# A change to a kernel

A Trainium2 kernel in raw Bass. Each change is traced through the code before it is run; then its result is given, and at the end why.

## The inputs

The reference program's inputs, by name, type and shape:

~~~text
x: float32 [8, 512, 512]
ctx_768: float32 [8, 512, 384]
L0_xattn_Wv: float32 [256, 512]
L0_xattn_bv: float32 [256]
L0_xattn_Wt: float32 [256, 384]
L0_xattn_bt: float32 [256]
L0_ffn_w1: float32 [2048, 512]
L0_ffn_conv_w: float32 [2048, 1, 3]
L0_ffn_conv_b: float32 [2048]
L0_ffn_w2: float32 [512, 2048]
L1_xattn_w_q: float32 [512, 512]
L1_xattn_b_q: float32 [512]
L1_xattn_w_k: float32 [384, 512]
L1_xattn_b_k: float32 [512]
L1_xattn_w_v: float32 [384, 512]
L1_xattn_b_v: float32 [512]
L1_xattn_w_o: float32 [512, 512]
L1_xattn_b_o: float32 [512]
L1_ffn_W_r: float32 [512, 512]
L1_ffn_W_k: float32 [512, 512]
L1_ffn_W_v: float32 [512, 512]
L1_ffn_mu_r: float32 [512]
L1_ffn_mu_k: float32 [512]
~~~

## The kernel

This version passes the check below. Parts that the changes do not touch are left out, as marked.

~~~python
from contextlib import ExitStack
import numpy as np
import concourse.bass as bass
from concourse import mybir
F32 = mybir.dt.float32
F16 = mybir.dt.float16
BF16 = mybir.dt.bfloat16
ALU = mybir.AluOpType
ACT = mybir.ActivationFunctionType
AX = mybir.AxisListType
P = 128
B, S, D = 8, 512, 512
DC, H0, F = 384, 256, 2048
NH, DH = 16, 32
TT = S // P
KD, KC, KH, KF = D // P, DC // P, H0 // P, F // P
NG = 4
# ... lines 18 to 20 left out
WS = 64.0
MROW = 3 * DH
MS = 64.0
class Tally:
    def __init__(self, sem, per, by=1, credited=None):
        self.sem, self.per, self.by = sem, per, by
        if credited is not None:
            credited.append(self)
    def count(self, b, k):
        return b * (self.per * self.by) + k * self.by + 1
    def wait(self, eng, b, k):
        n = self.count(b, k)
        if isinstance(n, int) and n <= 1:
            return
        eng.wait_ge(self.sem, n)
        if not isinstance(n, int) and eng.engine in (mybir.EngineType.Pool, mybir.EngineType.DVE, mybir.EngineType.SP):
            eng.nop(nofuse=True)
def program(nc, x_d, ctx_d, wv_d, bv_d, wt_d, bt_d, w1_d, cw_d, cb_d, w2_d,
            wq_d, bq_d, wk_d, bk_d, wvv_d, bvv_d, wo_d, bo_d, wr_d, wkk_d, wvo_d, mur_d, muk_d, out_d):
    with ExitStack() as ctx:
        X = ctx.enter_context(nc.sbuf_tensor("X", [P, B * TT * D], F32))
        ident = ctx.enter_context(nc.sbuf_tensor("ident", [P, P], F32))
        ones = ctx.enter_context(nc.sbuf_tensor("ones", [P, P], F32))
        mhalf = ctx.enter_context(nc.sbuf_tensor("mhalf", [P, TT], F32))
        banks = [ctx.enter_context(nc.psum_tensor(f"bank{i}", [P, 512], F32)) for i in range(8)]
        def tile(b, q):
            return X[:, bass.ds(b * (TT * D) + q * D, D)]
        wsum = ctx.enter_context(nc.sbuf_tensor("wsum", [P, 2 * B], F32))
        env = dict(nc=nc, wsum=wsum, X=X, ident=ident, ones=ones, mhalf=mhalf, banks=banks, tile=tile)
        with ExitStack() as ffn:
# ... lines 51 to 64 stand in the diff
    s_st, s_mv, s_ve, s_rstd, s_z, s_T = (tally(n, per) for n, per in
                                          (("st", TT), ("mv", TT), ("ve", 1), ("rstd", 1), ("z", TT), ("T", KD)))
    def stats(e, b, q):
# ... lines 68 to 70 left out
    def moments(e, b):
# ... lines 72 to 74 left out
    def normalise(e, b, tiles=range(TT)):
# ... lines 76 to 92 left out
    def chunk(e, b, c, bank, src=None):
# ... lines 94 to 96 left out
    def tensor(e, b, T, free, ready=None, src=None):
# ... lines 98 to 104 left out
def load_split(items, s_raw, s_hi, s_lo):
    def sync(e, which=range(len(items))):
        for n in which:
            src, stage, hi, lo = items[n]
            e.dma_start(stage.rearrange("p (c n) -> p c n", n=src.shape[2]), src).then_inc(s_raw[n], 16)
    def scalar(e, which=range(len(items))):
        for n in which:
            src, stage, hi, lo = items[n]
            e.wait_ge(s_raw[n], 16)
            e.activation(hi, stage, ACT.Copy, scale=WS).then_inc(s_hi, 1)
    def vector(e, which=range(len(items))):
        for n in which:
            src, stage, hi, lo = items[n]
            e.wait_ge(s_hi, n + 1)
            e.scalar_tensor_tensor(lo, stage, WS, hi, ALU.mult, ALU.subtract).then_inc(s_lo, 1)
    return sync, scalar, vector
# ... lines 121 to 123 left out
def cosine_attention(env, x_d, ctx_d, wv_d, bv_d, wt_d, bt_d, raw, w1_d, w2_d):
    nc, X, tile, banks, ident, ones = (env[k] for k in ("nc", "X", "tile", "banks", "ident", "ones"))
    with ExitStack() as ctx:
        sb = lambda n, shape, dt=F32: ctx.enter_context(nc.sbuf_tensor("a_" + n, shape, dt))
        sem = lambda n: ctx.enter_context(nc.semaphore("a_" + n))
        a = dict(st=sb("st", [P, TT, 6]), mv=sb("mv", [P, TT, 2]), ve=sb("ve", [P, TT]), rstd=sb("rstd", [P, TT]),
                 z=sb("z", [P, TT, D]))
        zh, zl = sb("zh", [P, KD, S], F16), sb("zl", [P, KD, S], F16)
        cf, ch, cl = sb("cf", [P, KC, S]), sb("ch", [P, KC, S], F16), sb("cl", [P, KC, S], F16)
        wvh, wvl = sb("wvh", [P, KD * H0], F16), sb("wvl", [P, KD * H0], F16)
# ... lines 134 to 141 left out
        T, PB, NT, NV, DB = banks[0:2] + banks[6:8], banks[2:4], banks[4], banks[5], banks[6:8] + banks[2:4]
        credited = []
        tally = lambda n, per, by=1: Tally(sem(n), per, by, credited)
        s_x, s_cf = tally("x", 1, 16), tally("cf", 1, 16)
        s_hi, s_lo, s_bias, s_const, s_ws = (sem(n) for n in ("hi", "lo", "bias", "const", "ws"))
        s_raw, s_next = [sem(f"raw{i}") for i in range(2)], [sem(f"next{i}") for i in range(2)]
        s_zh, s_zl = tally("zh", KD), tally("zl", KD)
# ... lines 149 to 155 left out
        stats, moments, normalise, ln_p, chunk, ln_t, s_T, s_z, s_rstd = norm_tools(env, a, sem, tally, s_x, parts=True)
        stage = pf[:, :, :].rearrange("p m s -> p (m s)")
        ws, wa, wvec = load_split([
# ... lines 159 to 184 left out
        def _(e):
# ... lines 186 to 200 left out
            def add(b):
# ... lines 202 to 212 left out
            def step(b, last):
                split(b, 0)
                split(b, 1)
                if not last:
                    ln_p(e, b + 1)
                    centre(b + 1)
                split(b, 2)
                split(b, 3)
                if not last:
                    context(b + 1)
                add(b)
            steps(e, step)
        @block.scalar
        def _(e):
            def high(b, c):
                s_proj.wait(e, b, 0)
                s_T.wait(e, b, c + 1)
                e.activation(zh[:, c, :], T[c][:, :], ACT.Copy).then_inc(s_zh.sem, 1)
# ... lines 231 to 269 left out
            def step(b, last):
                for i in range(2 * KH):
                    project(b, i)
                root_t(b)
                if not last:
                    context(b + 1)
                    normalised(b + 1, 0)
                    normalised(b + 1, 1)
                root_v(b)
                if not last:
                    normalised(b + 1, 2)
                    normalised(b + 1, 3)
                    for c in range(KD):
                        high(b + 1, c)
# ... lines 284 to 319 left out
            def step(b, last):
                if not last:
                    tokens(b + 1)
                weights(b)
                reciprocals(b)
                weight(b, 0)
                weight(b, 1)
                weigh(b, 0)
                weigh(b, 1)
                weight(b, 2)
                weight(b, 3)
                weigh(b, 2)
                weigh(b, 3)
                if not last:
                    for c in range(KD):
                        low(b + 1, c)
            steps(e, step)
        @block.tensor
        def _(e):
            e.wait_ge(s_const, 4)
            def project(b, i):
# ... lines 341 to 350 left out
                k, wh, wl, ih, il = (KD, wvh, wvl, zh, zl) if v else (KC, wth, wtl, ch, cl)
# ... lines 352 to 381 left out
            def transposed(b, c, prev=None):
                if c == 0:
                    s_z.wait(e, b, TT)
                if prev is not None and c < 2:
                    s_zl.wait(e, prev, c + 1)
                if prev is not None and c >= 2:
                    s_y.wait(e, prev, c - 1)
                chunk(e, b, c, T[c])
# ... lines 390 to 392 left out
            def step(b, last):
                for i in range(2 * KH):
                    project(b, i)
                norms_t(b)
                norms_v(b, (0, 1))
                dots(b, 0)
                norms_v(b, (2, 3))
                for q in range(1, TT):
                    dots(b, q)
                if not last:
                    for c in range(KD):
                        transposed(b + 1, c, b)
            steps(e, step)
def ternary_ffn(env, raw, w1_d, cw_d, cb_d, w2_d):
    nc, X, tile, banks, ident, ones = (env[k] for k in ("nc", "X", "tile", "banks", "ident", "ones"))
    with ExitStack() as ctx:
        sb = lambda n, shape, dt=F32: ctx.enter_context(nc.sbuf_tensor("f_" + n, shape, dt))
        sem = lambda n: ctx.enter_context(nc.semaphore("f_" + n))
        credited = []
        tally = lambda n, per, by=1: Tally(sem(n), per, by, credited)
# ... lines 413 to 417 left out
        NG, NQ = 8, 8
# ... lines 419 to 421 left out
        others = w2raw[:, NQ * S:].rearrange("p (j s i) -> p j s i", s=S, i=2)
        zhs, zls = sb("zh", [P, 2, KD, S], F16), sb("zl", [P, 2, KD, S], F16)
        zh = lambda odd, c: zhs[:, odd, c, :]
        zl = lambda odd, c: zls[:, odd, c, :]
# ... lines 426 to 429 left out
        part, top = sb("part", [P, S]), sb("top", [P, S])
# ... lines 431 to 436 left out
        GROUPS = ((0, NG), (NG, 14), (14, KF))
# ... lines 438 to 446 left out
        s_wd, s_ws, s_wp, s_wm, s_wt, s_wq, s_c = (sem(n) for n in ("wd", "ws", "wp", "wm", "wt", "wq", "c"))
        s_zh, s_zl = tally("zh", KD), tally("zl", KD)
# ... lines 449 to 455 left out
        s_l2, s_res = tally("l2", KF + TT - 1), tally("res", TT)
        s_tm = sem("tm")
        stats, moments, normalise, ln_p, chunk, ln_t, s_T, s_z, s_rstd = norm_tools(env, a, sem, tally, parts=True)
# ... lines 459 to 514 left out
            def step(b, odd, has_a, has_c, ahead, ahead2):
                for j in range(KF):
                    if has_c:
                        for r in in_step(lambda r: SCALED[r] - KF, j):
                            scaled(b - 2, odd, r)
                    if has_a:
                        for r in in_step(lambda r: SCALED[r], j):
                            scaled(b - 1, 1 - odd, r)
                    if ahead2 and j == 9:
                        ln_p(e, b + 2)
                        centre(b + 2)
                    tap(b, odd, j)
# ... lines 527 to 538 left out
        def _(e):
            def high(b, odd, c, bank):
                s_h.wait(e, b - 1, 0)
                s_T.wait(e, b, c + 1)
                e.activation(zh(odd, c), bank[:, :], ACT.Copy).then_inc(s_zh.sem, 1)
            def middle(b, odd, j):
                s_g.wait(e, b, j - NY + 1)
                s_h.wait(e, b, j + 1)
                e.activation(y[:, j % NY, :], hb(odd, j), ACT.Identity, bias=cb[:, j:j + 1],
                             scale=cwm[:, 3 * j + 1:3 * j + 2]).then_inc(s_y.sem, 1)
            def late(b, odd, j):
                s_c3.wait(e, b, j + 1 - NTP if odd or j >= NTP else min(j - 1, 0))
                e.activation(t[:, (j + odd) % NTP, 0:S - 1], hb(odd, j)[:, 1:S], ACT.Copy,
                             scale=cwm[:, 3 * j + 2:3 * j + 3]).then_inc(s_t.sem, 1)
# ... lines 553 to 644 left out
        def _(e):
# ... lines 646 to 689 left out
            def largest(b, odd, k):
                lo, hi = GROUPS[k]
# ... lines 692 to 802 left out
        def _(e):
# ... lines 804 to 840 left out
            def transposed(b, c, has_c):
                if c == 0:
                    s_r2.wait(e, b, TT)
                    s_s2b.wait(e, b - 1, 0)
                elif has_c:
                    s_res.wait(e, b - 3, c)
                chunk(e, b, c, zbank(c))
            def step(b, odd, has_a, has_c, ahead, ahead2):
                for j in range(KF):
                    linear1(b, odd, j)
                    if has_c:
                        for r in in_step(lambda r: SECOND[r] - KF, j):
                            linear2(b - 2, r)
                    if has_a:
                        for r in in_step(lambda r: SECOND[r], j):
                            linear2(b - 1, r, ahead)
                    if not has_a and j == 15:
                        e.wait_ge(s_wq, 2)
                        s_zl.wait(e, b + 1, 1)
                        for i in range(KF):
                            last = e.matmul(AB[:, :], ident16[:, :], w2q[:, i * D:(i + 1) * D],
                                            start=(i == 0), stop=(i == KF - 1))
                        last.then_inc(s_ws, 1)
                    if has_a and j == 4:
                        if not has_c:
                            e.wait_ge(s_wq, 3)
                        maxima(b - 1)
                    if has_a and j == 7:
                        spread(b - 1)
                    if ahead:
                        for c in in_step(lambda c: (10, 11, 12, 12)[c] if c < KD else -1, j):
                            transposed(b + 1, c, has_c)
# ... lines 873 to 886 left out
            s_res.wait(e, B - 1, 0)
            unshift()
            for r in range(KF):
                if r in TAIL_SHARED:
                    e.wait_ge(s_ga.sem, s_ga.count(B - 1, TAIL_SHARED.index(r) + 1))
# ... lines 892 to 912 stand in the diff
    with ExitStack() as ctx:
        sb = lambda n, shape, dt=F32: ctx.enter_context(nc.sbuf_tensor("s_" + n, shape, dt))
        sem = lambda n: ctx.enter_context(nc.semaphore("s_" + n))
        credited = []
        tally = lambda n, per, by=1: Tally(sem(n), per, by, credited)
# ... lines 918 to 937 stand in the diff
        s_cf = tally("cf", 1, 16)
        s_zh, s_zl, s_ch, s_cl = tally("zh", KD), tally("zl", KD), tally("ch", KC), tally("cl", 1)
        s_p, s_qkf, s_qkh, s_qkl = (tally(n, 2 * NG) for n in ("p", "qkf", "qkh", "qkl"))
        s_vp, s_V = tally("vp", NG), tally("V", NG)
        s_sh = [[tally(f"sh{n}{m}", NSH, 16) for n in "qk"] for m in range(NG)]
# ... lines 943 to 945 left out
        s_sc, s_ex, s_pv = tally("sc", 16 * NG), tally("ex", 16 * NG), tally("pv", 16 * NG)
        s_sum, s_dn, s_av = tally("sum", 4 * NG), tally("dn", 8 * NG), tally("av", NG)
# ... lines 948 to 954 stand in the diff
                                                          ("v", KC, wv_d, es, 0), ("o", KD, wo_d, es, KD * D))],
                                  s_raw, s_hi, s_lo)
        def group(b, m, ahead):
            return (b, m + ahead) if m + ahead < NG else (b + 1, m + ahead - NG)
        def steps(step, e, unrolled=False):
            def batch(b, first, last):
                for m in range(NG):
                    step(b, m, first, last)
# ... lines 963 to 973 left out
        def stack(e, b, m, w):
# ... lines 975 to 979 left out
            parts = ((qkh, qkh, qkl), (qkh, qkl, qkh))[w]
# ... lines 981 to 985 left out
        block = ctx.enter_context(nc.Block())
        @block.sync
        def _(e):
            def context(b):
                s_cl.wait(e, b, 0)
                e.dma_start(cf[:, :, :], (ctx_d[bass.ds(b * DC, DC), :]).rearrange("(c p) s -> p c s", p=P))\
                    .then_inc(s_cf.sem, 16)
            def step(b, m, first, last):
                proj = what(b, m, first, last)[0]
                if m == 0 and not last:
                    context(b + 1)
# ... lines 997 to 1002 stand in the diff
            context(0)
            ws(e, (1, 2, 3))
            for dst, src in ((bv, bv_d), (bo, bo_d)):
                e.dma_start(dst[:, :], src).then_inc(s_b, 16)
# ... lines 1007 to 1013 stand in the diff
            s_z.wait(e, 0, TT)
            e.memset(KA[MROW:MROW + 1, :, :, :], MS).then_inc(s_c, 1)
            e.wait_ge(s_c, 1)
            def context(b):
                s_ch.wait(e, b, KC)
                e.tensor_tensor(cl[:, :, :], cf[:, :, :], ch[:, :, :], ALU.subtract).then_inc(s_cl.sem, 1)
            def low(b, m, w):
                s_sh[(m - 1) % NG][w].wait(e, b, NSH if m else 0)
                s_qkh.wait(e, b, 2 * m + w + 1)
                e.tensor_tensor(qkl[:, w, :], qkf[:, :], qkh[:, w, :], ALU.subtract).then_inc(s_qkl.sem, 1)
            def summed(b, m, p, i):
                into, other = (E[:, s + 2 * i:s + 2 * i + 2, :] for s in SLOT[2 * p:2 * p + 2])
                s_pv.wait(e, b, 16 * m + 8 * p + 4)
                s_ex.wait(e, b, 16 * m + 8 * p + 4 + 2 * i + 2)
                e.tensor_tensor(into, into, other, ALU.add).then_inc(s_sum.sem, 1)
            def divided(b, m):
# ... lines 1030 to 1035 stand in the diff
                    if m == 2:
# ... lines 1037 to 1048 stand in the diff
                if div and m != 1:
                    divided(*div)
            context(0)
            e.wait_ge(s_b, 64)
            for m in range(2):
# ... lines 1054 to 1064 stand in the diff
                s_p.wait(e, b, -1)
                s_T.wait(e, b, c + 1)
                e.activation(zh[:, c, :], bank[:, :], ACT.Copy).then_inc(s_zh.sem, 1)
            def context(b, c):
                s_cf.wait(e, b, 1)
                s_vp.wait(e, b, 0)
                e.activation(ch[:, c, :], cf[:, c, :], ACT.Copy).then_inc(s_ch.sem, 1)
            def queries(b, m, w):
                s_qkl.wait(e, b, 2 * m + w)
                s_p.wait(e, b, 2 * m + w + 1)
                e.activation(qkf[:, :], (R6, R7)[w][:, :], ACT.Identity, bias=(bq, bk)[w][:, m:m + 1],
                             scale=1 / WS).then_inc(s_qkf.sem, 1)
# ... lines 1077 to 1099 left out
            def numerators(b, m):
                s_al.wait(e, b, m - 1)
                e.wait_ge(s_pv.sem, s_pv.count(b, 16 * (m + 1)))
                e.activation(AT[:, m % 2, :], NUM[:, :], ACT.Copy).then_inc(s_av.sem, 1)
            def divided(b, m):
                e.wait_ge(s_an.sem, s_an.count(b, m + 1))
# ... lines 1106 to 1108 left out
                e.activation(ath[:, m, :], AT[:, m % 2, :], ACT.Copy).then_inc(s_ah.sem, 1)
            def rows(b, m):
                s_mT.wait(e, b, m + 1)
                s_md[(m - 1) % NG].wait(e, b, 1 if m else 0)
                e.activation(mrow[:, :], MX[0][0:4, :], ACT.Copy, scale=-1.0 / MS).then_inc(s_mrow.sem, 1)
# ... lines 1114 to 1119 stand in the diff
                    for c in range(KC):
                        context(b + 1, c)
                if proj:
                    queries(*proj, 0)
                if div and N_UNIT[m] < 0:
                    numerators(*div)
# ... lines 1126 to 1134 stand in the diff
                        queries(*proj, 1)
                    if proj and u == min(V_UNITS[m][-1] + 1, UNITS - 1):
                        values(*proj)
# ... lines 1138 to 1141 left out
            wa(e, (0,))
            high(0, 0, R7)
            high(0, 1, R6)
            for c in range(KC):
# ... lines 1146 to 1156 left out
            wa(e, (3,))
# ... lines 1158 to 1160 left out
            e.wait_ge(s_lo, 4)
# ... lines 1162 to 1164 left out
            for q in range(TT):
                cols = slice(q * P, (q + 1) * P)
                e.wait_ge(s_an.sem, s_an.count(B - 1, NG) + q)
# ... lines 1168 to 1173 stand in the diff
                s_zh.wait(e, b, c + 1)
                e.tensor_tensor(zl[:, c, :], bank[:, :], zh[:, c, :], ALU.subtract)\
                    .then_inc(s_zl.sem, 1)
# ... lines 1177 to 1184 left out
            def divide(b, m):
                s_av.wait(e, b, m + 1)
                s_rc.wait(e, b, 4 * (m + 1))
                e.tensor_tensor(AT[:, m % 2, :], AT[:, m % 2, :], DEN[:, :], ALU.mult).then_inc(s_an.sem, 1)
            def residual(b, q, bank=R6):
                s_bo.wait(e, b, q + 1)
# ... lines 1191 to 1198 stand in the diff
                    for k in range(MAX_AHEAD):
                        maximum(*nxt, k)
                for u in range(UNITS):
                    if m == 1 and not first and u in RESIDUAL:
# ... lines 1203 to 1208 stand in the diff
                        for i in RC_UNITS[m].get(u, ()):
# ... lines 1210 to 1221 stand in the diff
            moments(e, 0)
            normalise(e, 0)
            wvec(e, (0,))
            for c in range(KD):
                low(0, c, (R7, R6)[c % 2])
            wvec(e, (1, 2))
            for k in range(UNITS):
                maximum(0, 0, k)
            wvec(e, (3,))
            steps(step, e)
            s_av.wait(e, B - 1, NG)
            for i in range(TT):
                cols = slice(i * P, (i + 1) * P)
# ... lines 1235 to 1242 stand in the diff
            def take(i):
                t, b, k = reader[i]
# ... lines 1245 to 1249 left out
            def queries(b, m, w, c):
                n, k, xh, xl = (("q", KD, zh, zl), ("k", KC, ch, cl))[w]
# ... lines 1252 to 1293 left out
            def attend(b, m, t):
                if t == 0:
                    s_av.wait(e, b, m)
                e.wait_ge(s_ex.sem, s_ex.count(b, 16 * m + 4 * t + 4))
# ... lines 1298 to 1300 left out
            def denominators(b, m, p):
                if p == 0:
                    s_an.wait(e, b, m)
                e.wait_ge(s_sum.sem, s_sum.count(b, 4 * m + 2 * p + 2))
# ... lines 1305 to 1316 stand in the diff
                        e.wait_ge(s_al.sem, s_al.count(b, NG) + q)
                    elif q == 0:
                        s_al.wait(e, b, NG)
                    take(i)
                    reader[i] = (s_res, b, q + 1)
                rows = lambda x: lambda c: x[:, c, q * P:(q + 1) * P]
                cols = lambda x: lambda c: x["o"][:, c * D:(c + 1) * D]
                last = product(banks[i][:, :], rows(ath), rows(atl), cols(wh), cols(wl), c, NG)
                if c == NG - 1:
                    last.then_inc(s_o.sem, 1)
            def step(b, m, first, last):
# ... lines 1328 to 1347 left out
                for u in range(UNITS):
                    if u == UNITS - 1 and nxt:
                        rows(*nxt)
# ... lines 1351 to 1358 stand in the diff
                        for q, c in OUTPUT.get(u, ()):
                            output(b - 1, q, c)
                    if proj and u in V_UNITS[m]:
                        values(*proj, V_UNITS[m].index(u))
                    if div and u == DN_LATE:
                        denominators(*div, 1)
                    if u in PV_UNIT:
                        attend(b, m, PV_UNIT.index(u))
            for c in range(KD):
                if c > 1:
                    s_zl.wait(e, 0, c - 1)
# ... lines 1370 to 1385 left out
            e.wait_ge(s_lo, 3)
# ... lines 1387 to 1389 left out
            e.wait_ge(s_lo, 4)
            steps(step, e)
            attend(B - 1, NG - 1, TT - 1)
            denominators(B - 1, NG - 1, 0)
            denominators(B - 1, NG - 1, 1)
# ... lines 1395 to 1401 stand in the diff
        sem = lambda n: ctx.enter_context(nc.semaphore("m_" + n))
        credited = []
# ... lines 1404 to 1436 stand in the diff
                s_out.wait(e, b, 0)
                e.dma_start(out_d[bass.ds(b, 1), :, :].rearrange("o (q p) d -> p (o q) d", p=P),
                            X[:, bass.ds(b * (TT * D), TT * D)].rearrange("p (q d) -> p q d", d=D))\
                    .then_inc(s_out.sem, 16)
            store(0)
            batches(e, 1, B, store)
# ... lines 1443 to 1451 stand in the diff
                    e.tensor_tensor(xl[:, i, :], xf[:, i % 3, :], xh[:, i, :], ALU.subtract).then_inc(s_xl.sem, 1)
            def squared(b):
                s_vp.wait(e, b, 0)
                for m in range(KD):
                    s_kh.wait(e, b, m + 1)
                    e.tensor_tensor(kl[:, m, :], kk[:, m % 3, :], kh[:, m, :], ALU.subtract).then_inc(s_kl.sem, 1)
            def step(b, last):
                if not last:
                    ln_p(e, b + 1)
# ... lines 1461 to 1468 stand in the diff
        @block.scalar
        def _(e):
            def transposed(b):
                s_xf.wait(e, b, 0)
                for c in range(KD):
                    s_T.wait(e, b, c + 1)
                    e.activation(zf[:, c, 1:S + 1], T[c % 2][:, :], ACT.Copy).then_inc(s_zf.sem, 1)
            def mix(b, i):
                if i < 2 * KD:
                    c = i % KD
                    s_zf.wait(e, b, c + 1)
                    s_xf.wait(e, b, max(i - 1, 0))
                    e.activation(part[:, i % 2, :], zf[:, c, 0:S], ACT.Copy, scale=omu[:, i:i + 1])\
                        .then_inc(s_part.sem, 1)
                if i:
                    if i == 1:
                        s_kp.wait(e, b, 0)
                    if i == KD + 1:
                        s_rp.wait(e, b, 0)
                    s_xf.wait(e, b, i)
                    e.activation(xh[:, i - 1, :], xf[:, (i - 1) % 3, :], ACT.Copy).then_inc(s_xh.sem, 1)
            def keys(b):
                s_vp.wait(e, b, 0)
                for m in range(KD):
                    s_kk.wait(e, b, max(m - 1, 0))
                    s_kp.wait(e, b, m + 1)
                    e.activation(kf[:, m % 2, :], KB[m % 2][:, :], ACT.Relu, scale=1 / WS).then_inc(s_kf.sem, 1)
# ... lines 1496 to 1499 left out
                    e.activation(kh[:, m, :], kk[:, m % 3, :], ACT.Copy).then_inc(s_kh.sem, 1)
            def gate(b, q):
# ... lines 1502 to 1511 stand in the diff
                    gate(b, q)
# ... lines 1513 to 1525 stand in the diff
        def _(e):
            def mix(b, i):
                c = i % KD
                s_part.wait(e, b, i + 1)
                s_xl.wait(e, b, max(i - 2, 0))
                e.scalar_tensor_tensor(xf[:, i % 3, :], zf[:, c, 1:S + 1], mu[:, i:i + 1], part[:, i % 2, :],
                                       ALU.mult, ALU.add).then_inc(s_xf.sem, 1)
            def gated(b, q):
                s_r.wait(e, b, q + 1)
                s_vp.wait(e, b, q + 1)
                s_x.wait(e, b, max(q - 1, 0))
                e.scalar_tensor_tensor(y[:, q % 2, :], VB[q % 2][:, :], 1 / WS, r[:, q, :], ALU.mult, ALU.mult)\
                    .then_inc(s_y.sem, 1)
# ... lines 1539 to 1547 stand in the diff
                    if not last:
# ... lines 1549 to 1562 stand in the diff
        def _(e):
            def product(bank, wide_h, wide_l, tall_h, tall_l, n):
# ... lines 1565 to 1569 left out
            def keys(b):
                for m in range(KD):
                    if m == 0:
                        s_xl.wait(e, b, KD)
# ... lines 1574 to 1577 left out
            def gates(b):
                for q in range(TT):
                    if q == 0:
                        s_xl.wait(e, b, 2 * KD)
                    s_r.wait(e, b, max(q - 1, 0))
                    rows = lambda x: lambda c: x[:, KD + c, q * P:(q + 1) * P]
                    product(RB[q % 2][:, :], rows(xh), rows(xl), lambda c: wh[1][:, c * D:(c + 1) * D],
                            lambda c: wl[1][:, c * D:(c + 1) * D], KD).then_inc(s_rp.sem, 1)
            def values(b):
                for q in range(TT):
# ... lines 1588 to 1591 left out
                    product(VB[q % 2][:, :], rows(kh), rows(kl), lambda c: wh[2][:, c * D:(c + 1) * D],
                            lambda c: wl[2][:, c * D:(c + 1) * D], KD).then_inc(s_vp.sem, 1)
            def step(b, last, first=False):
# ... lines 1595 to 1606 stand in the diff
def kernel(**inputs):
    import numpy as _np
# ... lines 1609 to 1612 left out
    col = lambda v: v.reshape(-1, P).T
    wide = lambda v: _np.broadcast_to(v, (P, v.shape[0]))
    laid = [
        ("x", g["x"].reshape(B * S, D)),
# ... lines 1617 to 1640 left out
~~~

## The check

Each version is built for the chip and then run in the instruction-level simulator with its race detector on. The run must end, and the outputs must be finite and agree with the reference within bounds. A version can fail by a data race, a semaphore race, a deadlock, NaN or inf, wrong values, a read of memory that it has not written, or a refusal by the build. The simulator fills memory that was never written with NaN and refuses most reads of bytes that still belong to an earlier tile.

## Change 1, to the kernel above

~~~diff
--- before.py
+++ after.py
@@ -51,14 +51,19 @@
             raw = [ffn.enter_context(nc.sbuf_tensor(n, [P, KD * F], F32)) for n in ("w1raw", "w2raw")]
             cosine_attention(env, x_d, ctx_d, wv_d, bv_d, wt_d, bt_d, raw, w1_d, w2_d)
             ternary_ffn(env, raw, w1_d, cw_d, cb_d, w2_d)
-        softmax_attention(env, ctx_d, wq_d, bq_d, wk_d, bk_d, wvv_d, bvv_d, wo_d, bo_d)
-        channel_mix(env, wr_d, wkk_d, wvo_d, mur_d, muk_d, out_d)
-def credit(nc, tallies):
+        with ExitStack() as both:
+            sm = lambda n, shape, dt=F32: both.enter_context(nc.sbuf_tensor("sm_" + n, shape, dt))
+            env.update(zz=sm("zz", [P, 2 * KD * (S + 1)], F16), cx=sm("cx", [P, 4 * KD * S], F16),
+                       wq=sm("wq", [P, 2 * KD * D], F16), wkv=sm("wkv", [P, 4 * KC * D], F16),
+                       mu=sm("mu", [P, 2 * KD]), omu=sm("omu", [P, 2 * KD]))
+            softmax_attention(env, ctx_d, wq_d, bq_d, wk_d, bk_d, wvv_d, bvv_d, wo_d, bo_d, wr_d, wkk_d, mur_d, muk_d)
+            channel_mix(env, wvo_d, out_d)
+def credit(nc, tallies, done=()):
     with nc.Block() as block:
         @block.sync
         def _(e):
             for t in tallies:
-                e.sem_inc(t.sem, 1)
+                e.sem_inc(t.sem, 1 + (t.per * t.by if t in done else 0))
 def norm_tools(env, a, sem, tally, load=None, parts=False):
     nc, X, tile = env["nc"], env["X"], env["tile"]
     st, mv, ve, rstd, z = a["st"], a["mv"], a["ve"], a["rstd"], a["z"]
@@ -892,21 +897,22 @@
                 else:
                     e.wait_ge(s_gq.sem, s_gq.count(B - 1, sum(i not in TAIL_SHARED for i in range(r + 1))))
                 products(r)
-def softmax_attention(env, ctx_d, wq_d, bq_d, wk_d, bk_d, wv_d, bv_d, wo_d, bo_d):
+def softmax_attention(env, ctx_d, wq_d, bq_d, wk_d, bk_d, wv_d, bv_d, wo_d, bo_d, wr_d, wkk_d, mur_d, muk_d):
     nc, X, tile, banks, ident, ones = (env[k] for k in ("nc", "X", "tile", "banks", "ident", "ones"))
     UNITS = 4 * TT
     NSH = 12
     SPARSE_K, SPARSE_V = (-1, 1, 3), (5, 7, 9, 12)
     K_UNITS = (SPARSE_K, (-1, 0, 1), (2, 3, 4), SPARSE_K)
     V_UNITS = (SPARSE_V, (12, 13, 14, 15), SPARSE_V, SPARSE_V)
-    T_UNITS, STATS_UNITS = (4, 6, 8, 11), (1, 3, 6, 10)
+    T_UNITS, STATS_UNITS = (4, 6, 8, 10), (1, 3, 6, 10)
     OUTPUT = {1: ((0, 0),), 2: ((0, 1),), 3: ((0, 2), (0, 3)), 5: ((1, 0),), 6: ((1, 1),), 7: ((1, 2), (1, 3)),
               9: ((2, 0),), 10: ((2, 1),), 11: ((2, 2), (2, 3)), 13: ((3, 0),), 14: ((3, 1),), 15: ((3, 2), (3, 3))}
     RESIDUAL = {4: 0, 8: 1, 12: 2}
     A_UNIT, A_LATE = UNITS - 1, 6
+    MIX_UNITS, XF_UNITS = (2, 4, 8, 10, 13), (3, 5, 9, 11)
     N_UNIT = (-1, -1, 3, -1)
     LATE_RC = {10: (0,), 14: (1, 2, 3)}
-    RC_UNITS, AN_UNIT = ({14: (0, 1, 2, 3)}, {8: (0,), 10: (1,), 12: (2,), 13: (3,)}, LATE_RC, LATE_RC), 14
+    RC_UNITS, AN_UNIT = ({14: (0, 1, 2, 3)}, {7: (0,), 9: (1,), 12: (2,), 13: (3,)}, LATE_RC, LATE_RC), 14
     SLOT = (0, 4, 8, 4)
     MAX_AHEAD = 2
     PV_UNIT, DN_LATE = (6, 10, 14), 6
@@ -918,20 +924,30 @@
         z = sb("z", [P, TT, D])
         a = dict(st=sb("st", [P, TT, 6]), mv=sb("mv", [P, TT, 2]), ve=sb("ve", [P, TT]), rstd=sb("rstd", [P, TT]),
                  z=z)
-        zh, zl = sb("zh", [P, KD, S], F16), sb("zl", [P, KD, S], F16)
-        cf, ch, cl = sb("cf", [P, KC, S]), sb("ch", [P, KC, S], F16), sb("cl", [P, KC, S], F16)
-        wh, wl = {}, {}
-        for n, k in (("q", KD), ("k", KC), ("v", KC), ("o", KD)):
-            wh[n], wl[n] = sb(f"w{n}h", [P, k * D], F16), sb(f"w{n}l", [P, k * D], F16)
+        zz, cx, wq, wkv, mu, omu = (env[k] for k in ("zz", "cx", "wq", "wkv", "mu", "omu"))
+        rows_of = lambda x, lo, hi: x[:, lo * S:hi * S].rearrange("p (c s) -> p c s", s=S)
+        zh, zl = rows_of(zz, 0, KD), rows_of(zz, KD, 2 * KD)
+        cf = cx[:, 0:2 * KC * S].bitcast(F32).rearrange("p (c s) -> p c s", s=S)
+        ch, cl = rows_of(cx, 2 * KC, 3 * KC), rows_of(cx, 3 * KC, 4 * KC)
+        qkh, qkl = rows_of(cx, 4 * KC, 4 * KC + 2), rows_of(cx, 4 * KC + 2, 4 * KC + 4)
+        part_w = lambda x, k, i: x[:, i * k * D:(i + 1) * k * D]
+        wh = dict(q=part_w(wq, KD, 0), k=part_w(wkv, KC, 0), v=part_w(wkv, KC, 2), o=sb("woh", [P, KD * D], F16)[:, :])
+        wl = dict(q=part_w(wq, KD, 1), k=part_w(wkv, KC, 1), v=part_w(wkv, KC, 3), o=sb("wol", [P, KD * D], F16)[:, :])
         bq, bk, bv, bo = sb("bq", [P, NG]), sb("bk", [P, NG]), sb("bv", [P, NG]), sb("bo", [P, D])
         qkf = sb("qkf", [P, S])
-        qkh, qkl = sb("qkh", [P, 2, S], F16), sb("qkl", [P, 2, S], F16)
         QA, KA = sb("QA", [P, NG, 4, S], F16), sb("KA", [P, NG, 4, S], F16)
         V = sb("V", [P, NG, TT, 4 * DH])
         mx, mrow = sb("mx", [P, TT, 4]), sb("mrow", [4, S], F16)
         E = sb("E", [P, 12, S])
         AT = sb("AT", [P, 2, S])
         ath, atl = sb("ath", [P, NG, S], F16), sb("atl", [P, NG, S], F16)
+        zf = zz[:, :].bitcast(F32).rearrange("p (c s) -> p c s", s=S + 1)
+        xh, xl = rows_of(cx, 0, 2 * KD), rows_of(cx, 2 * KD, 4 * KD)
+        flat = lambda x: x.rearrange("p m h s -> p (m h s)").bitcast(F32)
+        raw_k, raw_r = flat(QA[:, 0:2, :, :]), flat(QA[:, 2:4, :, :])
+        part = [flat(KA[:, 0:1, :, :])[:, k * S:(k + 1) * S] for k in range(2)]
+        xf = [flat(KA[:, 1:2, :, :])[:, k * S:(k + 1) * S] for k in range(2)] + [qkf[:, :]]
+        mixed_h = [(wq[:, 0:KD * D], wq[:, KD * D:]), (wkv[:, 0:KD * D], wkv[:, KD * D:2 * KD * D])]
         SC, MX, NUM, DEN, R6, R7 = banks[0:2], banks[2:4], banks[4], banks[5], banks[6], banks[7]
         s_hi, s_lo, s_b, s_c = (sem(n) for n in ("hi", "lo", "b", "c"))
         s_raw = [sem(f"raw{i}") for i in range(4)]
@@ -948,7 +964,11 @@
         s_rc, s_an = tally("rc", 4 * NG), tally("an", NG)
         s_ab, s_ah, s_al = (tally(n, NG) for n in ("ab", "ah", "al"))
         s_o, s_res, s_bo = tally("o", TT), tally("res", TT), tally("bo", TT)
-        stats, moments, normalise, ln_p, chunk, ln_t, s_T, s_z, s_rstd = norm_tools(env, a, sem, tally, parts=True)
+        s_mu, s_omu, s_mhi, s_mlo = (sem(n) for n in ("mu", "omu", "mhi", "mlo"))
+        s_mraw = [sem(f"mraw{n}") for n in range(2)]
+        s_part, s_xf, s_xh, s_xl = (tally(n, 2 * KD) for n in ("part", "xf", "xh", "xl"))
+        norm_env = dict(env, tile=lambda b, q: tile(0 if isinstance(b, int) and b == B else b, q))
+        stats, moments, normalise, ln_p, chunk, ln_t, s_T, s_z, s_rstd = norm_tools(norm_env, a, sem, tally, parts=True)
         qs, es = QA[:, :, :, :].rearrange("p m h s -> p (m h s)").bitcast(F32), E[:, :, :].rearrange("p u s -> p (u s)")
         ws, wa, wvec = load_split([(d.rearrange("(c p) n -> p c n", p=P), st[:, o:o + k * D], wh[n][:, :], wl[n][:, :])
                                    for n, k, d, st, o in (("q", KD, wq_d, qs, 0), ("k", KC, wk_d, qs, KD * D),
@@ -997,6 +1017,10 @@
                 if proj:
                     stack(e, *proj, 0)
                     stack(e, *proj, 1)
+                if last and m == 2:
+                    e.wait_ge(s_sc.sem, s_sc.count(b, 16 * 2))
+                    e.dma_start(raw_k.rearrange("p (c n) -> p c n", n=D), wkk_d.rearrange("(c p) n -> p c n", p=P))\
+                        .then_inc(s_mraw[0], 16)
             for dst, src in ((bq, bq_d), (bk, bk_d)):
                 e.dma_start(dst[:, :], src).then_inc(s_b, 16)
             ws(e, (0,))
@@ -1007,7 +1031,12 @@
             stack(e, 0, 0, 0)
             stack(e, 0, 1, 0)
             stack(e, 0, 1, 1)
+            e.dma_start(mu[:, 0:KD], muk_d).then_inc(s_mu, 16)
+            e.dma_start(mu[:, KD:2 * KD], mur_d).then_inc(s_mu, 16)
             steps(step, e)
+            e.wait_ge(s_sc.sem, s_sc.count(B - 1, 16 * NG))
+            e.dma_start(raw_r.rearrange("p (c n) -> p c n", n=D), wr_d.rearrange("(c p) n -> p c n", p=P))\
+                .then_inc(s_mraw[1], 16)
         @block.gpsimd
         def _(e):
             ln_p(e, 0)
@@ -1030,6 +1059,12 @@
                 s_o.wait(e, b, 0)
                 s_ah.wait(e, b, m + 1)
                 e.tensor_tensor(atl[:, m, :], AT[:, m % 2, :], ath[:, m, :], ALU.subtract).then_inc(s_al.sem, 1)
+            def mixed(i):
+                s_vp.wait(e, B - 1, NG)
+                for w in range(2):
+                    s_sh[NG - 1][w].wait(e, B - 1, NSH)
+                s_xh.wait(e, 0, i + 1)
+                e.tensor_tensor(xl[:, i, :], xf[i % 3], xh[:, i, :], ALU.subtract).then_inc(s_xl.sem, 1)
             def step(b, m, first, last):
                 proj, nxt, div = what(b, m, first, last)
                 if proj:
@@ -1037,12 +1072,20 @@
                         context(b + 1)
                     low(*proj, 0)
                     low(*proj, 1)
+                if last and m == 1:
+                    s_p.wait(e, b, 2 * NG - 1)
+                    e.memset(zf[:, :, 0:1], 0.0).then_inc(s_omu, 1)
+                    e.wait_ge(s_mu, 32)
+                    e.tensor_scalar(omu[:, :], mu[:, :], -1.0, 1.0, ALU.mult, ALU.add).then_inc(s_omu, 1)
                 summed(b, m, 0, 0)
                 summed(b, m, 0, 1)
+                if last and m == 3:
+                    mixed(0)
+                    mixed(1)
                 if m == 2:
                     divided(b, 0)
                 e.tensor_tensor(tile(b, m), tile(b, m), bo[:, :], ALU.add).then_inc(s_bo.sem, 1)
-                if m == 0 and not last:
+                if m == 0:
                     ln_p(e, b + 1)
                 summed(b, m, 1, 0)
                 summed(b, m, 1, 1)
@@ -1054,11 +1097,15 @@
                 low(0, m, 0)
                 low(0, m, 1)
             steps(step, e)
+            mixed(2)
+            mixed(3)
             for q in range(TT):
                 e.wait_ge(s_ah.sem, s_ah.count(B - 1, NG) + q)
                 cols = slice(q * P, (q + 1) * P)
                 e.tensor_tensor(atl[:, NG - 1, cols], AT[:, 1, cols], ath[:, NG - 1, cols], ALU.subtract)\
                     .then_inc(s_al.sem, 1)
+            for i in range(KD, 2 * KD):
+                mixed(i)
         @block.scalar
         def _(e):
             def high(b, c, bank):
@@ -1114,6 +1161,23 @@
                 e.wait_ge(s_mrow.sem, s_mrow.count(b, m + 1))
                 s_sc.wait(e, b, 16 * (m + 1) - 16 * NG)
                 e.dma_start(QA[MROW:MROW + 1, m, :, :], mrow[0:4, :]).then_inc(s_md[m].sem, 16)
+            def shifted(c):
+                s_p.wait(e, B - 1, 2 * NG - 1)
+                s_T.wait(e, B, c + 1)
+                e.activation(zf[:, c, 1:S + 1], R7[:, :], ACT.Copy).then_inc(s_zh.sem, 1)
+            def mix(i):
+                if i < 2 * KD:
+                    c = i % KD
+                    if i == 0:
+                        e.wait_ge(s_sc.sem, s_sc.count(B - 1, 16 * 2))
+                        e.wait_ge(s_omu, 2)
+                        s_vp.wait(e, B - 1, NG)
+                    s_zh.wait(e, B, c + 1)
+                    s_xf.wait(e, 0, max(i - 1, 0))
+                    e.activation(part[i % 2], zf[:, c, 0:S], ACT.Copy, scale=omu[:, i:i + 1]).then_inc(s_part.sem, 1)
+                if i:
+                    s_xf.wait(e, 0, i)
+                    e.activation(xh[:, i - 1, :], xf[(i - 1) % 3], ACT.Copy).then_inc(s_xh.sem, 1)
             def step(b, m, first, last):
                 proj, nxt, div = what(b, m, first, last)
                 if m == 2 and not last:
@@ -1126,9 +1190,14 @@
                 for u in range(UNITS):
                     if u == UNITS - 1 and nxt:
                         rows(*nxt)
-                    if m == 1 and not last and u - 1 in T_UNITS:
-                        high(b + 1, T_UNITS.index(u - 1), R7)
+                    if m == 1 and u - 1 in T_UNITS:
+                        if last:
+                            shifted(T_UNITS.index(u - 1))
+                        else:
+                            high(b + 1, T_UNITS.index(u - 1), R7)
                     exponential(b, m, u)
+                    if last and m == 3 and u in MIX_UNITS:
+                        mix(MIX_UNITS.index(u))
                     if div and u == N_UNIT[m]:
                         numerators(*div)
                     if proj and u == K_UNITS[m][-1] + 1:
@@ -1168,6 +1237,12 @@
                 e.activation(AT[:, 1, cols], AT[:, 1, cols], ACT.Identity, bias=bv[:, NG - 1:NG]).then_inc(s_ab.sem, 1)
                 e.wait_ge(s_ab.sem, s_ab.count(B - 1, NG) + q)
                 e.activation(ath[:, NG - 1, cols], AT[:, 1, cols], ACT.Copy).then_inc(s_ah.sem, 1)
+            for i in range(KD + 1, 2 * KD + 1):
+                mix(i)
+            e.wait_ge(s_mraw[1], 16)
+            s_p.wait(e, B - 1, 2 * NG)
+            s_vp.wait(e, B - 1, NG)
+            e.activation(mixed_h[1][0], raw_r, ACT.Copy, scale=WS).then_inc(s_mhi, 1)
         @block.vector
         def _(e):
             def low(b, c, bank):
@@ -1191,8 +1266,17 @@
                 s_o.wait(e, b, q + 1)
                 e.scalar_tensor_tensor(tile(b, q), bank[:, :], 1 / WS, tile(b, q), ALU.mult, ALU.add)\
                     .then_inc(s_res.sem, 1)
+            def mix(i):
+                s_part.wait(e, 0, i + 1)
+                s_xl.wait(e, 0, max(i - 2, 0))
+                if i == 2:
+                    s_qkl.wait(e, B - 1, 2 * NG)
+                e.scalar_tensor_tensor(xf[i % 3], zf[:, i % KD, 1:S + 1], mu[:, i:i + 1], part[i % 2],
+                                       ALU.mult, ALU.add).then_inc(s_xf.sem, 1)
             def step(b, m, first, last):
                 proj, nxt, div = what(b, m, first, last)
+                if last and m == 0:
+                    s_res.wait(e, 1, 0)
                 if m == 2 and not first:
                     residual(b - 1, TT - 1)
                 if nxt:
@@ -1203,6 +1287,16 @@
                         residual(b - 1, RESIDUAL[u])
                     if m == 1 and not last and u - 1 in T_UNITS:
                         low(b + 1, T_UNITS.index(u - 1), R7)
+                    if last and m == 3:
+                        if u == 1:
+                            e.wait_ge(s_mraw[0], 16)
+                            s_p.wait(e, b, 2 * NG - 1)
+                            e.tensor_scalar(mixed_h[0][0], raw_k, WS, None, ALU.mult).then_inc(s_mlo, 1)
+                            e.wait_ge(s_mlo, 1)
+                            e.scalar_tensor_tensor(mixed_h[0][1], raw_k, WS, mixed_h[0][0], ALU.mult, ALU.subtract)\
+                                .then_inc(s_mlo, 1)
+                        if u in XF_UNITS:
+                            mix(XF_UNITS.index(u))
                     if nxt and u + MAX_AHEAD < UNITS:
                         maximum(*nxt, u + MAX_AHEAD)
                     if div:
@@ -1210,12 +1304,12 @@
                             reciprocals(*div, i)
                     if div and u == AN_UNIT:
                         divide(*div)
-                    if m == 0 and not last:
+                    if m == 0:
                         if u in STATS_UNITS:
                             stats(e, b + 1, STATS_UNITS.index(u))
                         if u == STATS_UNITS[-1]:
                             moments(e, b + 1)
-                    if m == 1 and not last and u < TT:
+                    if m == 1 and u < TT:
                         normalise(e, b + 1, (u,))
             for q in range(TT):
                 stats(e, 0, q)
@@ -1235,8 +1329,16 @@
                 reciprocals(B - 1, NG - 1, i)
                 e.wait_ge(s_rc.sem, s_rc.count(B - 1, 4 * (NG - 1) + i + 1))
                 e.tensor_tensor(AT[:, 1, cols], AT[:, 1, cols], DEN[:, cols], ALU.mult).then_inc(s_an.sem, 1)
+            mix(KD)
             for q in range(TT):
+                if q:
+                    mix(KD + q)
                 residual(B - 1, q, (R6, R7)[q % 2])
+                if q == 2:
+                    e.wait_ge(s_mhi, 1)
+                    s_p.wait(e, B - 1, 2 * NG)
+                    e.scalar_tensor_tensor(mixed_h[1][1], raw_r, WS, mixed_h[1][0], ALU.mult, ALU.subtract)\
+                        .then_inc(s_mlo, 1)
         @block.tensor
         def _(e):
             reader = {}
@@ -1305,12 +1407,12 @@
                 for h in range(4):
                     e.matmul(DEN[h * DH:(h + 1) * DH, :], ones[:, 0:DH], E[:, SLOT[2 * p] + h, :], start=(p == 0), stop=(p == 1))\
                         .then_inc(s_dn.sem, 1)
-            def transposed(b, c):
+            def transposed(b, c, end=False):
                 if c == 0:
                     s_z.wait(e, b, TT)
                 take(7)
                 chunk(e, b, c, R7)
-                reader[7] = (s_zl, b, c + 1)
+                reader[7] = (s_zh if end else s_zl, b, c + 1)
             def output(b, q, c, i=6, end=False):
                 if c == 0:
                     if end:
@@ -1351,8 +1453,8 @@
                     score(b, m, u)
                     if nxt and u + MAX_AHEAD < UNITS:
                         maximum(*nxt, u + MAX_AHEAD)
-                    if m == 1 and not last and u in T_UNITS:
-                        transposed(b + 1, T_UNITS.index(u))
+                    if m == 1 and u in T_UNITS:
+                        transposed(b + 1, T_UNITS.index(u), last)
                     if proj and u in K_UNITS[m]:
                         queries(*proj, 1, K_UNITS[m].index(u))
                     if m == 1 and not first:
@@ -1395,7 +1497,7 @@
             for q in range(TT):
                 for c in range(NG):
                     output(B - 1, q, c, 6 + q % 2, True)
-def channel_mix(env, wr_d, wkk_d, wvo_d, mur_d, muk_d, out_d):
+def channel_mix(env, wvo_d, out_d):
     nc, X, tile, banks, ident = (env[k] for k in ("nc", "X", "tile", "banks", "ident"))
     with ExitStack() as ctx:
         sb = lambda n, shape, dt=F32: ctx.enter_context(nc.sbuf_tensor("m_" + n, shape, dt))
@@ -1404,33 +1506,31 @@
         tally = lambda n, per, by=1: Tally(sem(n), per, by, credited)
         a = dict(st=sb("st", [P, TT, 6]), mv=sb("mv", [P, TT, 2]), ve=sb("ve", [P, TT]), rstd=sb("rstd", [P, TT]),
                  z=sb("z", [P, TT, D]))
-        stage = sb("stage", [P, 3, KD * D])
-        zf = sb("zf", [P, KD, S + 1])
-        mu, omu = sb("mu", [P, 2 * KD]), sb("omu", [P, 2 * KD])
+        zz, cx, wq, wkv, mu, omu = (env[k] for k in ("zz", "cx", "wq", "wkv", "mu", "omu"))
+        stage = sb("stage", [P, KD * D])
+        zf = zz[:, :].bitcast(F32).rearrange("p (c s) -> p c s", s=S + 1)
         part, xf = sb("part", [P, 2, S]), sb("xf", [P, 3, S])
-        xh, xl = sb("xh", [P, 2 * KD, S], F16), sb("xl", [P, 2 * KD, S], F16)
+        xh, xl = (cx[:, k * 2 * KD * S:(k + 1) * 2 * KD * S].rearrange("p (c s) -> p c s", s=S) for k in range(2))
         kf, kk = sb("kf", [P, 2, S]), sb("kk", [P, 3, S])
         kh, kl = sb("kh", [P, KD, S], F16), sb("kl", [P, KD, S], F16)
         r, y = sb("r", [P, TT, D]), sb("y", [P, 2, D])
-        wh = [sb(f"wh{i}", [P, KD * D], F16) for i in range(3)]
-        wl = [sb(f"wl{i}", [P, KD * D], F16) for i in range(3)]
+        wh = [wq[:, 0:KD * D], wkv[:, 0:KD * D], sb("wvh", [P, KD * D], F16)[:, :]]
+        wl = [wq[:, KD * D:], wkv[:, KD * D:2 * KD * D], sb("wvl", [P, KD * D], F16)[:, :]]
         T, KB, RB, VB = banks[0:2], banks[2:4], banks[4:6], banks[6:8]
-        s_hi, s_lo, s_mu, s_c = (sem(n) for n in ("hi", "lo", "mu", "c"))
-        s_raw = [sem(f"raw{i}") for i in range(3)]
+        s_hi, s_lo = sem("hi"), sem("lo")
+        s_raw = [sem("raw")]
         s_zf = tally("zf", KD)
         s_part, s_xf, s_xh, s_xl = (tally(n, 2 * KD) for n in ("part", "xf", "xh", "xl"))
         s_kp, s_kf, s_kk, s_kh, s_kl = (tally(n, KD) for n in ("kp", "kf", "kk", "kh", "kl"))
         s_rp, s_r, s_vp, s_y, s_x = (tally(n, TT) for n in ("rp", "r", "vp", "y", "x"))
         s_out = tally("out", 1, 16)
+        others = len(credited)
         ln_v, ln_p, ln_t, s_T, s_z = norm_tools(env, a, sem, tally)
-        ws, wa, wvec = load_split([(d.rearrange("(c p) n -> p c n", p=P), stage[:, i, :], wh[i][:, :], wl[i][:, :])
-                                   for i, d in enumerate((wkk_d, wr_d, wvo_d))], s_raw, s_hi, s_lo)
-        credit(nc, credited)
+        ws, wa, wvec = load_split([(wvo_d.rearrange("(c p) n -> p c n", p=P), stage[:, :], wh[2], wl[2])], s_raw, s_hi, s_lo)
+        credit(nc, credited, [s_zf, s_part, s_xf, s_xh, s_xl, *credited[others:]])
         block = ctx.enter_context(nc.Block())
         @block.sync
         def _(e):
-            e.dma_start(mu[:, 0:KD], muk_d).then_inc(s_mu, 16)
-            e.dma_start(mu[:, KD:2 * KD], mur_d).then_inc(s_mu, 16)
             ws(e)
             def store(b):
                 s_x.wait(e, b, TT)
@@ -1443,9 +1543,6 @@
             s_out.wait(e, B, 0)
         @block.gpsimd
         def _(e):
-            e.memset(zf[:, :, 0:1], 0.0).then_inc(s_c, 1)
-            e.wait_ge(s_mu, 32)
-            e.tensor_scalar(omu[:, :], mu[:, :], -1.0, 1.0, ALU.mult, ALU.add).then_inc(s_c, 1)
             def mixed(b):
                 for i in range(2 * KD):
                     s_xh.wait(e, b, i + 1)
@@ -1461,8 +1558,6 @@
                 squared(b)
                 if not last:
                     mixed(b + 1)
-            ln_p(e, 0)
-            mixed(0)
             step(0, False)
             batches(e, 1, B - 1, lambda b: step(b, False))
             step(B - 1, True)
@@ -1502,10 +1597,12 @@
                 s_y.wait(e, b, 0)
                 s_rp.wait(e, b, q + 1)
                 e.activation(r[:, q, :], RB[q % 2][:, :], ACT.Sigmoid, scale=1 / WS).then_inc(s_r.sem, 1)
-            def step(b, last):
+            def step(b, last, first=False):
                 keys(b)
                 if not last:
                     transposed(b + 1)
+                if first:
+                    wa(e)
                 for q in range(TT):
                     if not last:
                         mix(b + 1, q)
@@ -1513,13 +1610,7 @@
                 if not last:
                     for i in range(TT, 2 * KD + 1):
                         mix(b + 1, i)
-            e.wait_ge(s_c, 2)
-            wa(e, (0,))
-            transposed(0)
-            for i in range(2 * KD + 1):
-                mix(0, i)
-            wa(e, (1, 2))
-            step(0, False)
+            step(0, False, True)
             batches(e, 1, B - 1, lambda b: step(b, False))
             step(B - 1, True)
         @block.vector
@@ -1539,9 +1630,11 @@
             def add(b, q):
                 s_y.wait(e, b, q + 1)
                 e.tensor_tensor(tile(b, q), tile(b, q), y[:, q % 2, :], ALU.add).then_inc(s_x.sem, 1)
-            def step(b, last):
+            def step(b, last, first=False):
                 if not last:
                     ln_v(e, b + 1)
+                    if first:
+                        wvec(e)
                     for i in range(KD):
                         mix(b + 1, i)
                 for q in range(TT):
@@ -1549,14 +1642,7 @@
                         mix(b + 1, KD + q)
                     gated(b, q)
                     add(b, q)
-            ln_v(e, 0)
-            e.wait_ge(s_mu, 32)
-            e.wait_ge(s_c, 2)
-            wvec(e, (0,))
-            for i in range(2 * KD):
-                mix(0, i)
-            wvec(e, (1, 2))
-            step(0, False)
+            step(0, False, True)
             batches(e, 1, B - 1, lambda b: step(b, False))
             step(B - 1, True)
         @block.tensor
@@ -1595,12 +1681,10 @@
                 keys(b)
                 if not last:
                     ln_t(e, b + 1, T, s_zf)
+                gates(b)
                 if first:
-                    e.wait_ge(s_lo, 3)
-                gates(b)
+                    e.wait_ge(s_lo, 1)
                 values(b)
-            ln_t(e, 0, T, s_zf)
-            e.wait_ge(s_lo, 1)
             step(0, False, True)
             batches(e, 1, B - 1, lambda b: step(b, False))
             step(B - 1, True)
~~~

### Trace

1. The hunks in order:
- `program`: a `both` stack holds `zz`, `cx`, `wq`, `wkv`, `mu`, `omu` across both later phases. `credit` adds one whole batch to tallies in `done`.
- softmax tables: the last `T_UNITS` entry goes 11 to 10, `RC_UNITS[1]` moves to 7 and 9, and `MIX_UNITS` and `XF_UNITS` are new.
- softmax buffers: `zh`/`zl` become views of `zz`, and `cf`, `ch`, `cl`, `qkh`, `qkl` views of `cx`. Aliases `zf`, `xh`, `xl`, `raw_k`, `raw_r`, `part`, `xf`, `mixed_h` are added.
- semaphores `s_mu`, `s_omu`, `s_mhi`, `s_mlo`, `s_mraw`, and tallies `s_part`, `s_xf`, `s_xh`, `s_xl`. `norm_env` maps batch B to tile 0.
- sync: DMAs of `mu`, `raw_k`, `raw_r`.
- gpsimd: `mixed`, the `zf` memset, `omu`.
- scalar: `shifted`, `mix`, the hi half of the second weight.
- vector: `mix`, `raw_k` split, second lo half, statistics for batch B.
- tensor: transposes of batch B into R7.
- channel_mix: the prologue for batch 0 is removed, and only `wvo` is loaded there.

2. Shapes of the aliases. `zz` has 2*4*513 = 4104 f16 per partition, which as F32 is 2052 = 4*513, the size of `zf`. `cx` has 16 rows of 512: `cf` rows 0-5, `ch` 6-8, `cl` 9-11, `qkh` 12-13, `qkl` 14-15. `xh` takes rows 0-7 and `xl` rows 8-15. `QA[:, 0:2]` is 4096 f16 = 2048 F32 = KD*D. `KA[:, 0:1]` is 1024 F32, two rows of S. Every size matches.

3. Does `zf` overwrite a live `zh` or `zl`? Their last readers are the query projections. `s_p.wait(e, b, 2 * NG - 1)` asks for 7 of the 8 projections, and in the order 2m+w the seventh is q of m=3. Both `shifted` and the memset wait for it. The memset touches column 0 and `shifted` columns 1 to 512, so they are disjoint. `mix(0)` waits `s_omu` 2 and `s_zh.wait(e, B, c + 1)`. The credit 1 plus B*KD earlier increments plus c+1 from `shifted` reaches that count exactly.

4. Can R7 be overwritten too early? `transposed(..., end=True)` does `take(7)`, with `reader[7] = (s_zh ...)`, which `shifted` increments after reading R7. Values for m=1 start at unit 12, after the last transpose at unit 10 and `shifted` at u=11. The order is closed by `take(7)`; its body is partly left out.

5. Does `xh` or `xl` hit live context data? Scalar `mix(0)` and gpsimd `mixed` wait `s_vp.wait(e, B - 1, NG)`, after which the last batch needs neither `ch` nor `cl`. The Trainium skill states that matmuls complete in program order, so the earlier key products are done too. `mixed` also waits `s_sh[NG - 1][w]` at NSH, so the last `qkh`/`qkl` DMAs have landed. `xf[2]` is `qkf`; vector `mix(2)` waits `s_qkl` at 2*NG, after gpsimd has read `qkf`.

6. `part` and `xf[0..1]` lie in `KA` groups 0 and 1. Scalar waits `s_sc` at 32 of the last batch, and vector inherits that through `s_part`. `raw_k` over QA groups 0-1 is issued after the same count, and `raw_r` after 64. These close on the printed waits.

7. Weights. Vector at m=3, u=1 waits `s_mraw[0]` and `s_p` 7 before overwriting `wq`. The q weights are dead by then. `wkv[:, 0:4096]` covers all of k and part of v; scalar waits `s_p` 8 and `s_vp` NG before the hi half, and vector follows through `s_mhi`. Data order is sound; whether these waits can all be met is a separate question.

8. Mix handshake during the last m=3. Scalar runs `mix(0..4)` at units 2, 4, 8, 10, 13, and vector `mix(0..3)` at 3, 5, 9, 11. Scalar `mix(1)` at u=4 writes part 1 and then needs one xf, from vector u=3. Scalar `mix(4)` at u=13 needs `s_xf` 4, met by vector's `mix(3)` at u=11. gpsimd `mixed(0)` and `mixed(1)` need `s_xh` 2, from scalar `mix(2)` at u=8; they precede `summed(b, 3, 1, ·)`. Vector `mix(3)` at u=11 needs `s_xl` 1, from `mixed(0)`. The steady part closes.

9. Tail of scalar, after its per-q loop:
~~~python
for i in range(KD + 1, 2 * KD + 1):
    mix(i)
e.wait_ge(s_mraw[1], 16)
...
e.activation(mixed_h[1][0], raw_r, ...).then_inc(s_mhi, 1)
~~~
So `mix(5)`, `mix(6)`, `mix(7)`, `mix(8)` precede the only increment of `s_mhi`. In `mix(8)` the first branch is skipped (8 < 8 is false), but `if i:` runs `s_xf.wait(e, 0, 8)`. With per = 8 and by = 1 this asks for 0 + 8 + 1 = 9: the credit of 1 and eight xf results.

10. Tail of vector, after the last divisions:
- `mix(KD)` is `mix(4)`: fifth xf.
- q=0: `residual(0)`.
- q=1: `mix(5)`, `residual(1)`: sixth xf.
- q=2: `mix(6)`, `residual(2)`: seventh xf; then `if q == 2: e.wait_ge(s_mhi, 1)`.
- q=3: `mix(7)`, the eighth xf.

Can scalar reach its `s_mhi` activation with only seven? Its `mix(7)` needs `s_xf` 6 for part and then 7 for `xh[6]`; both are met. `mix(8)` needs the eighth, and `s_xf` stands at 1 + 7 = 8 against 9.

11. Is there another source? `s_xf` is incremented only in vector's `mix`. `s_mhi` is incremented only by that scalar activation; `s_hi` of `load_split` is a different semaphore. Queues are in order on both engines, which the Trainium skill gives as strict FIFO, so vector cannot run `mix(7)` past the wait and scalar cannot skip `mix(8)`. Vector waits for scalar's `s_mhi`, and scalar waits for vector's eighth `s_xf`. The cycle does not depend on timing. gpsimd's `mixed(7)` waits on `s_xh` 8 and stops as well.

12. Remaining places. `done` in channel_mix covers `s_zf`, `s_part`, `s_xf`, `s_xh`, `s_xl` and the norm tallies; `credited[others:]` starts after `s_out`, so 1 + per stands for batch 0 already done. `keys(0)` there reads `xh`, `xl` and weights finished in the earlier phase, but that phase does not end. The vector wait `s_res.wait(e, 1, 0)` for tile 0 is long met at b=7. Moving `RC_UNITS[1]` to unit 7 leaves `denominators` at tensor unit 6 ahead of it.

13. Weighing: the aliasing waits close on the printed lines, and no data race was found before the tail. The hang between vector's `e.wait_ge(s_mhi, 1)` at q=2 and scalar's `s_xf.wait(e, 0, 8)` in `mix(8)` is certain on every schedule. The forecast is a deadlock at the end of the softmax phase.

Verdict before the run: it deadlocks (chance of passing: 3 in 100).

### Result

The version deadlocked.

~~~text
DeadlockException: Deadlock detected!
simulate(): machine quiescent with 7 timeline(s) still parked — deadlock:
  Core 0: ACT waits for DVE, DVE waits for ACT.
  The program has branches, so an instruction said to be still to come may never run.
  Core 0: ACT is stuck at I-10383 (Activation, kernel.py:1180): s_xf (Sem227) is 8 and must be >= 9. DVE I-11671 (TensorScalarPtr, kernel.py:1274) would add 1, but comes 3 instructions after I-11667, where DVE is stuck.
  Core 0: DVE is stuck at I-11667 (EventSemaphore, just before kernel.py:1340): s_mhi (Sem222) is 0 and must be >= 1. ACT I-10387 (Activation, kernel.py:1245) would add 1, but comes 2 instructions after I-10383, where ACT is stuck.
  Core 0: PL is stuck at I-7444 (TensorTensor, kernel.py:1067): s_xh (Sem228) is 8 and must be >= 9. ACT I-10383 (Activation, kernel.py:1180) would add 1, but ACT is stuck at it.
  Core 0: PE is stuck at I-14176 (EventSemaphore, just after kernel.py:1351): barrier_Pool_Activation_PE_DVE_SP_release (Sem97) is 0 and must be >= 1. PL I-14183 (EventSemaphore) would add 4, but comes 4 instructions after I-7444, where PL is stuck; 2 more instructions would add to it.
  Core 0: SP is stuck at I-14180 (EventSemaphore, just after kernel.py:1038): barrier_Pool_Activation_PE_DVE_SP_release (Sem97) is 0 and must be >= 1. PL I-14183 (EventSemaphore) would add 4, but comes 4 instructions after I-7444, where PL is stuck; 2 more instructions would add to it.
~~~

## Trying a fix

Steps 9 to 11 found this: DVE's wait for `s_mhi` (0 of 1) at q=2 holds back the `mix(7)` that would lift `s_xf` from 8 to the 9 ACT needs in `mix(8)`. The wait must follow `mix(7)`; PL's `s_xh` and both barrier waits are consequences.

~~~diff
--- before.py
+++ after.py
@@ -1335,5 +1335,5 @@
                     mix(KD + q)
                 residual(B - 1, q, (R6, R7)[q % 2])
-                if q == 2:
+                if q == TT - 1:
                     e.wait_ge(s_mhi, 1)
                     s_p.wait(e, B - 1, 2 * NG)
~~~

At q=3 `mix(7)` raises `s_xf` to 9 before vector waits, so scalar finishes `mix(8)` and reaches `s_mhi`; `mixed(7)` then gets its ninth `s_xh`. `s_mlo` keeps its count, no memory is added, and the block's end still orders the weights before channel_mix. The remaining risk is that phase, which never ran: its credits of 1 + per and its new first step count out on the printed lines, but norm_tools is partly left out. Chance of passing: 87 in 100.

The patched version stopped with an error in the simulator.

~~~text
RuntimeError: Attempt to update semaphore #133 m_mv but uncleared and last updated by a_T
~~~

### A second try, on top of the first

The first fault is gone: softmax ended, and `credit` of channel_mix now fails on `m_mv`. The change adds ten semaphores in softmax and drops four in channel_mix, six more overall. The first message gave `s_xf` 227, `s_xh` 228; so `s_xl` is 229, softmax's norm tallies 230 to 235, and channel_mix runs from `hi` 236 to `st` 255. The 256 on the core, of which some are reserved, are then used up, and `mv` gets 133, once `a_T`, never cleared. `mv`, `ve`, `rstd`, `z`, `T` lie beyond: five too many. One repair is to save five without reuse of uncleared ones under new names. The mix tallies end softmax at 1 + 2 * KD, exactly the credit `done` gives, so one set can serve both phases; `s_mraw` can reuse two idle `s_raw`. That saves six.

~~~diff
--- before.py
+++ after.py
@@ -56,5 +56,7 @@
             env.update(zz=sm("zz", [P, 2 * KD * (S + 1)], F16), cx=sm("cx", [P, 4 * KD * S], F16),
                        wq=sm("wq", [P, 2 * KD * D], F16), wkv=sm("wkv", [P, 4 * KC * D], F16),
-                       mu=sm("mu", [P, 2 * KD]), omu=sm("omu", [P, 2 * KD]))
+                       mu=sm("mu", [P, 2 * KD]), omu=sm("omu", [P, 2 * KD]),
+                       mix=[Tally(both.enter_context(nc.semaphore("sm_" + n)), 2 * KD)
+                            for n in ("part", "xf", "xh", "xl")])
             softmax_attention(env, ctx_d, wq_d, bq_d, wk_d, bk_d, wvv_d, bvv_d, wo_d, bo_d, wr_d, wkk_d, mur_d, muk_d)
             channel_mix(env, wvo_d, out_d)
@@ -966,6 +968,7 @@
         s_o, s_res, s_bo = tally("o", TT), tally("res", TT), tally("bo", TT)
         s_mu, s_omu, s_mhi, s_mlo = (sem(n) for n in ("mu", "omu", "mhi", "mlo"))
-        s_mraw = [sem(f"mraw{n}") for n in range(2)]
-        s_part, s_xf, s_xh, s_xl = (tally(n, 2 * KD) for n in ("part", "xf", "xh", "xl"))
+        s_mraw = s_raw[:2]
+        s_part, s_xf, s_xh, s_xl = env["mix"]
+        credited.extend(env["mix"])
         norm_env = dict(env, tile=lambda b, q: tile(0 if isinstance(b, int) and b == B else b, q))
         stats, moments, normalise, ln_p, chunk, ln_t, s_T, s_z, s_rstd = norm_tools(norm_env, a, sem, tally, parts=True)
@@ -1240,5 +1243,5 @@
             for i in range(KD + 1, 2 * KD + 1):
                 mix(i)
-            e.wait_ge(s_mraw[1], 16)
+            e.wait_ge(s_mraw[1], 32)
             s_p.wait(e, B - 1, 2 * NG)
             s_vp.wait(e, B - 1, NG)
@@ -1290,5 +1293,5 @@
                     if last and m == 3:
                         if u == 1:
-                            e.wait_ge(s_mraw[0], 16)
+                            e.wait_ge(s_mraw[0], 32)
                             s_p.wait(e, b, 2 * NG - 1)
                             e.tensor_scalar(mixed_h[0][0], raw_k, WS, None, ALU.mult).then_inc(s_mlo, 1)
@@ -1521,5 +1524,5 @@
         s_raw = [sem("raw")]
         s_zf = tally("zf", KD)
-        s_part, s_xf, s_xh, s_xl = (tally(n, 2 * KD) for n in ("part", "xf", "xh", "xl"))
+        s_part, s_xf, s_xh, s_xl = env["mix"]
         s_kp, s_kf, s_kk, s_kh, s_kl = (tally(n, KD) for n in ("kp", "kf", "kk", "kh", "kl"))
         s_rp, s_r, s_vp, s_y, s_x = (tally(n, TT) for n in ("rp", "r", "vp", "y", "x"))
@@ -1528,5 +1531,5 @@
         ln_v, ln_p, ln_t, s_T, s_z = norm_tools(env, a, sem, tally)
         ws, wa, wvec = load_split([(wvo_d.rearrange("(c p) n -> p c n", p=P), stage[:, :], wh[2], wl[2])], s_raw, s_hi, s_lo)
-        credit(nc, credited, [s_zf, s_part, s_xf, s_xh, s_xl, *credited[others:]])
+        credit(nc, credited, [s_zf, *credited[others:]])
         block = ctx.enter_context(nc.Block())
         @block.sync
~~~

With six fewer, channel_mix's `T` gets 254, below the end, and the total equals that of the passing kernel. The shared tallies enter channel_mix at 9, as before by credit. Each reused `s_raw` had 16 from one DMA, long waited for, so 32 means the second landed. Two risks remain: that softmax calls `credit` after the extension, which is likely since its norm tallies come later, and that channel_mix's body, not yet run, hides another fault. Chance of passing: 84 in 100.

The patched version passed the check.

The pass confirms both repairs in the simulator; the patched version was not run on a chip. The patch cures both faults. It puts the second lo half behind `residual(3)` in VectorE's queue. The first try's "must" is too strict: by the printed lines, moving ScalarE's activation and its waits ahead of `mix(8)` would also have broken the cycle (not run). The shared tallies and the reused `s_raw` were tested together.

## Why change 1 failed

An increment queued behind a wait cannot satisfy that wait, nor any other wait that must pass before that one can be met. This follows from the code and from the strict FIFO queues that the Trainium skill gives for ScalarE and VectorE. Before the change, VectorE called `wvec(e, (1, 2))` only after all of its `mix(0, i)`, and ScalarE called `wa(e, (1, 2))` only after its own, so no wait for these two hi halves stood ahead of a `mix(0, i)` result. The wait in `wvec(e, (0,))` did, but ScalarE's `wa(e, (0,))` came ahead of all of its mixes and needed none of their results. The same cycle would hang a chip (not run).

The second fault follows another rule: the Trainium skill gives a NeuronCore 256 semaphores, and the simulator refuses an update, under a new name, of one that an earlier phase left uncleared. Semaphores of a closed phase therefore do not come back for free. Before the change the program held six fewer, so its last phase still got fresh ones.

The trace in hindsight. The forecast of a deadlock was right, and by the right cause: steps 9 to 11 decided it, and the first try's run got past that point once the wait had moved.

The trace missed the second fault. Step 1 lists the new semaphores and tallies, and step 12 checks the credits of channel_mix, but neither adds up how many semaphores the whole program takes.

The result settles the handshake of step 8, since ScalarE reached `mix(8)` and VectorE the q = 2 wait. The patched version keeps the aliases of steps 2 to 7, and its pass supports them in the simulator only. Of the credits in step 12 it keeps those of `s_zf` and the norm tallies; the four mix tallies now carry their counts over instead. Step 4 leaned on the partly left-out body of `take`.

To carry over. When a change threads a pipeline and a one-off handshake through two in-order engines, list each engine's instructions in program order and check that no wait stands ahead of an increment which the other engine needs before it can signal. Then count the semaphores of the whole program, including those that closed phases left uncleared.
